# A change to a kernel

A Trainium2 kernel in raw Bass for eight cores. Each change is traced through the code before it is run; then its result is given, and at the end why.

## The inputs

From the reference program:

~~~python
kernel_name = 'mk_sandwich_d1_jaxref_4096_1839da'
def setup_inputs(seed: int = 0):
    np.random.seed(seed)
    _w = jnp.asarray
    def _L0_attn_setup():
        import math
        import jax, jax.numpy as jnp
        import numpy as np
        NUM_HEADS = 32
        HIDDEN = 4096
        HEAD_DIM = HIDDEN // NUM_HEADS
        NEG_INF = -1e+30
        def _alibi_slopes(n: int) -> jnp.ndarray:
            cp2 = 2 ** math.floor(math.log2(n))
            base = 2.0 ** (-2.0 ** (-(math.log2(cp2) - 3)))
            slopes = base ** np.arange(1, cp2 + 1, dtype=np.float64)
            if cp2 != n:
                extra_base = 2.0 ** (-2.0 ** (-(math.log2(2 * cp2) - 3)))
                rem = min(cp2, n - cp2)
                extra = extra_base ** np.arange(1, 1 + 2 * rem, 2, dtype=np.float64)
                slopes = np.concatenate([slopes, extra])
            return jnp.asarray(slopes, dtype=jnp.float32)
        key = jax.random.key(seed)
        k1, k2, k3 = jax.random.split(key, 3)
        B, S = (2, 2048)
        hidden_states = jax.random.normal(k1, (B, S, HIDDEN), dtype=jnp.float32)
        Wqkv = jax.random.normal(k2, (HIDDEN, NUM_HEADS * HEAD_DIM + 2 * HEAD_DIM), dtype=jnp.float32) * 0.02
        Wo = jax.random.normal(k3, (HIDDEN, HIDDEN), dtype=jnp.float32) * 0.02
        return {'hidden_states': hidden_states, 'Wqkv': Wqkv, 'Wo': Wo}
    _L0_attn_in = _L0_attn_setup()
    def _L0_ffn_setup():
        import jax, jax.numpy as jnp
        import numpy as np
        import math
        D = 4096
        TOKENS = (4, 2048)
        P = 0.8
        def conn_dense(kernel, x):
            w = jnp.where(kernel, jnp.asarray(1.0, x.dtype), jnp.asarray(-1.0, x.dtype))
            return x @ w
        def ei_dense(x, kernel, scale, p):
            in_dim = x.shape[-1]
            ne = round(in_dim * p)
            x_exc = x[..., :ne]
            x_inh = x[..., ne:]
            xx = jnp.concatenate([x_exc, -p / (1.0 - p) * x_inh], axis=-1)
            return scale * conn_dense(kernel, xx)
        key = jax.random.key(seed)
        ks = jax.random.split(key, 4)
        x = jax.random.normal(ks[0], (*TOKENS, D), dtype=jnp.float32)
        k0 = jax.random.bernoulli(ks[1], 0.5, (D, D))
        k1 = jax.random.bernoulli(ks[2], 0.5, (D, D))
        k2 = jax.random.bernoulli(ks[3], 0.5, (D, D))
        s = jnp.asarray(1.0 / math.sqrt(D), dtype=jnp.float32)
        return {'x': x, 'k0': k0, 's0': s, 'k1': k1, 's1': s, 'k2': k2, 's2': s}
    _L0_ffn_in = _L0_ffn_setup()
    _d = {
        "L0_attn_hidden_states": _L0_attn_in["hidden_states"],
        "L0_attn_Wqkv": _L0_attn_in["Wqkv"],
        "L0_attn_Wo": _L0_attn_in["Wo"],
        "L0_ffn_k0": _L0_ffn_in["k0"],
        "L0_ffn_s0": _L0_ffn_in["s0"],
        "L0_ffn_k1": _L0_ffn_in["k1"],
        "L0_ffn_s1": _L0_ffn_in["s1"],
        "L0_ffn_k2": _L0_ffn_in["k2"],
        "L0_ffn_s2": _L0_ffn_in["s2"],
    }
    _x0 = _d["L0_attn_hidden_states"]
    _d["L0_attn_hidden_states"] = jax.random.normal(jax.random.fold_in(jax.random.key(seed), 1), (8, 2048, 4096), dtype=_x0.dtype)
    del _x0
    return _d
~~~

## The kernel

This version passes the check below. Parts that the changes do not touch are left out, as marked.

~~~python
import math
import contextlib
import numpy as np
import ml_dtypes
import concourse.bass as bass
import concourse.mybir as mybir
from concourse.bass_utils import run_bass_kernel_spmd
F32 = mybir.dt.float32
BF16 = mybir.dt.bfloat16
U8 = mybir.dt.uint8
U32 = mybir.dt.uint32
F8 = mybir.dt.float8e4
AF = mybir.ActivationFunctionType
ALU = mybir.AluOpType
D = 4096
# ... lines 16 to 32 left out
KIB = 512
GA, GB, QO = 0, 56 * KIB, 112 * KIB
XN = 56 * KIB
G0 = 80 * KIB
Y0 = (40 * KIB, 48 * KIB, 88 * KIB, 96 * KIB)
RAW = (32 * KIB, 36 * KIB, 71 * KIB, 75 * KIB)
CODE = tuple((40 + 4 * n) * KIB for n in range(4))
MADE = tuple((56 + 5 * n) * KIB for n in range(3))
HP = 28 * KIB
SLOT = 4 * KIB
# ... lines 43 to 48 stand in the diff
SLOPES = _slopes()
def _tier(h):
    if h < 4:
# ... lines 52 to 88 left out
LN_AT = {("wo", 0): (0, 1), ("qkv", 1): (1, 0), ("wo", 1): (0, 2),
# ... lines 90 to 97 left out
LN_ORDER = {0: (0, 1, 2, 3), 1: (0, 2, 1, 3), 2: (0, 1, 2, 3)}
BASE, EVAB, QB, JB = {}, {}, {}, {}
_n = _ea = _q = _j3 = 0
for _st in ORDER:
    BASE[_st], EVAB[_st], QB[_st], JB[_st] = _n, _ea, _q, _j3
# ... lines 103 to 110 left out
XUSE = [(0, 0, tl) for tl in range(4)]
# ... lines 112 to 121 left out
X_POOL = ([(1, 3, tl) for tl in LN_ORDER[1]]
          + [(2, 2, tl) for tl in range(4)] + [(2, 3, tl) for tl in range(4)])
def x_queue(use):
    return 1 if use in X_POOL else 0
def x_count(use, kind=None):
    same = [x for x in XUSE[4:] if x_queue(x) == x_queue(use)
            and kind in (None, x[0])]
    return same.index(use) + 1
# ... lines 130 to 154 left out
def zrow(kind, i, tl):
    return 4 * LNI[kind, i] + LN_ORDER[kind].index(tl)
# ... lines 157 to 166 left out
N_UNITS = 96
# ... lines 168 to 191 left out
def t_slots(stage):
    if stage[0] == "wo":
        if stage in LN2_AT:
            return [15 + 5 * n for n in range(4)], [13 + 5 * n for n in range(4)]
        return [6 + 6 * n for n in range(4)], [4 + 6 * n for n in range(4)]
    if stage[0] == "qkv":
        return [7 + 7 * n for n in range(4)], [5 + 7 * n for n in range(4)]
    return [6 + 6 * n for n in range(4)], [4 + 6 * n for n in range(4)]
def build_program():
# ... lines 201 to 203 left out
    wo_h = nc.dram_tensor("wo", [32, 128, D], F32, kind="ExternalInput").ap()
    k_h = [nc.dram_tensor(f"k{n}", [32, 128, D], U8, kind="ExternalInput").ap()
# ... lines 206 to 214 left out
    w8_h = [nc.dram_tensor(f"w8_{n}", [112, 128, 2048], U8, kind="Internal").ap()
            for n in range(3)]
    wqb_h = nc.dram_tensor("wqb", [34, 128, D], BF16, kind="Internal").ap()
    wob_h = nc.dram_tensor("wob", [32, 128, D], BF16, kind="Internal").ap()
# ... lines 219 to 222 left out
    big = sbt("big", [128, 144 * KIB], BF16)
# ... lines 224 to 226 left out
    xf = sbt("xf", [128, D], F32)
# ... lines 228 to 244 left out
    c1 = sbt("c1", [128, 4, 4], F32)
    bnf = sbt("bnf", [128, 4, 8, 6], F32)
    mvf = sbt("mvf", [128, 4, 2], F32)
    rsf = sbt("rsf", [128, 4], F32)
    rss = sbt("rss", [128, 4], F32)
    cc = sbt("cc", [128, 4], F32)
    cm = sbt("cm", [128, 4], F32)
# ... lines 252 to 255 left out
    def sem(name):
        return ctx.enter_context(nc.semaphore(name))
# ... lines 258 to 261 left out
    sPc = sem("sPc")
# ... lines 263 to 279 left out
    sTr = sem("sTr")
    sTev = sem("sTev")
    sXL = [[sem("sXLS0"), sem("sXLS1")], [sem("sXLP0"), sem("sXLP1")]]
# ... lines 283 to 285 left out
    sO2 = sem("sO2")
    sOUT = [[sem("sOUTS0"), sem("sOUTS1")], [sem("sOUTP0"), sem("sOUTP1")]]
    sWB = [sem(f"sWB{n}") for n in range(NS)]
    sRaw = [sem(f"sRaw{n}") for n in range(4)]
    sCode = sem("sCode")
    sUsed = sem("sUsed")
    sMade = sem("sMade")
    sCSt = [sem(f"sCSt{n}") for n in range(4)]
    sMSt = [sem(f"sMSt{n}") for n in range(3)]
    sE0 = sem("sE0")
    sE1 = sem("sE1")
    sY0 = sem("sY0")
# ... lines 298 to 303 stand in the diff
    AN = tmp[:, 2304:2816].bitcast(BF16).rearrange("p (a t n) -> p a t n", a=2, t=4)
    def piece(n):
        return ring[:, (n % NS) * 1024:(n % NS) * 1024 + 1024]
# ... lines 307 to 310 left out
    def qf(h):
        return big[:, QO + h * TB:QO + (h + 1) * TB]
    def xn_moving(c):
        return big[:, XN:XN + 4 * D].rearrange("p (t f) -> p t f", t=4)[
            :, :, c * 128:(c + 1) * 128]
    def xn_tile(tl, c):
        lo = XN + tl * D + c * 128
# ... lines 318 to 321 left out
    def op_tile(base, slot, hp, c):
        lo = base + hp * HP + slot * SLOT + c * 128
        return big[:, lo:lo + 128]
    def op_half(base, slot, hp):
        lo = base + hp * HP + slot * SLOT
        return big[:, lo:lo + SLOT]
    def ytm(i, tl, lo, hi):
        return big[:, y_off(i, tl) + lo:y_off(i, tl) + hi]
    def y3tm(i, tl, lo, hi):
        return big[:, y3_off(i, tl) + lo:y3_off(i, tl) + hi]
    def zn(kind, i, tl):
        lo = ZNO[tl % 2] if kind == 0 else y_off(i, tl)
        return big[:, lo:lo + D]
    def t_dst(kind, i, tl, r):
        if kind == 0:
            lo = XN + tl * D + r * 1024
        elif i == 0:
            lo = tl * D + r * 1024
        else:
            slot = (0, 3)[tl // 2] if r < 2 else (1, 2)[tl // 2]
            lo = h_base(i) + (tl % 2) * HP + slot * SLOT + (r % 2) * 1024
# ... lines 343 to 350 stand in the diff
    def code(u):
        return big[:, CODE[u % 4]:CODE[u % 4] + 4 * KIB].bitcast(U32)
    def code8(u):
        return big[:, CODE[u % 4]:CODE[u % 4] + 4 * KIB].bitcast(F8)
    def made(u):
        return big[:, MADE[u % 3]:MADE[u % 3] + 5 * KIB].bitcast(U32)
    def x0_moving(c):
        return big[:, 0:4 * D].rearrange("p (t f) -> p t f", t=4)[
            :, :, c * 128:(c + 1) * 128]
    def chunk0(base, c):
        return big[:, base + c * TB:base + (c + 1) * TB]
# ... lines 362 to 369 left out
    class Once:
# ... lines 371 to 373 left out
        def wait_ge(self, s, v):
            if v > self.seen.get(id(s), 0):
                self.seen[id(s)] = v
                self.e.wait_ge(s, v)
    def w8_unit(u, lo, hi):
        n, uu = u // 32, u % 32
        if n < 2:
            rows = w8_h[n][(uu // 2) * 7:(uu // 2) * 7 + 7]
        else:
            rows = w8_h[n].rearrange("(j k q) p f -> j k q p f", j=4, k=7)[
# ... lines 384 to 389 stand in the diff
                    in_=code(u)[:, 0:512].bitcast(U8).rearrange(
                        "p (k f) -> p k f", k=2)).then_inc(sCSt[u % 4], 16)
    def made_store(e, u):
        e.wait_ge(sMade, u + 1)
        e.dma_start(out=w8_unit(u, 0, 5),
                    in_=made(u).bitcast(U8).rearrange("p (k f) -> p k f", k=5)
                    ).then_inc(sMSt[u % 3], 16)
    def all_stored(e):
        for n in range(4):
            e.wait_ge(sCSt[n], 16 * (N_UNITS // 4))
        for n in range(3):
            e.wait_ge(sMSt[n], 16 * (N_UNITS // 3))
# ... lines 402 to 405 left out
    def x_load(e, use):
        kind, i, tl = use
        u = XI[use]
        r0 = i * TB + tl * 128
        src = x1_h if kind == 2 else x_h
        for hf in range(2):
            before = XUSE[u - 1]
            if before[0] < 2:
# ... lines 414 to 427 stand in the diff
        for hf in range(2):
            if kind == 1:
                e.wait_ge(sX1, 2 * N1[use] + hf + 1)
                e.dma_start(out=x1_h[r0:r0 + 128, hf * 2048:(hf + 1) * 2048],
                            in_=xf[:, hf * 2048:(hf + 1) * 2048]
                            ).then_inc(sX1S[x_queue(use)][hf], 16)
# ... lines 434 to 440 stand in the diff
            @blk.sync
            def _(sy):
                for dst, src in ((idt[:], id_h), (onr[:], onr_h),
                                 (tri[:], tri_h), (cs[:], cs_h), (eb[:], eb_h),
                                 (sv1[:], sv_h)):
                    sy.dma_start(out=dst, in_=src).then_inc(sCon, 16)
# ... lines 447 to 462 left out
        with nc.Block() as blk:
            @blk.gpsimd
            def _(gp):
                gw = Once(gp)
                def ring_load(stage):
                    kind, i = stage
                    for m in range(NPIECES[stage]):
                        n = BASE[stage] + m
# ... lines 471 to 473 left out
                        else:
                            src = (wob_h if i else wo_h)[p]
                        if n >= NS:
                            gw.wait_ge(sPc, n - NS + 1)
                            if n - NS < BACK:
                                gp.wait_ge(sWB[n % NS], 16 * back_count(n - NS))
                        gp.dma_start(out=piece(n), in_=src[:, q * 1024:(q + 1) * 1024]
                                     ).then_inc(sW[1][n % NS], 16)
                ring_load(("qkv", 0))
# ... lines 483 to 507 stand in the diff
                    gp.wait_ge(sOUT[1][hf], 16 * 8)
            @blk.sync
            def _(sy):
                sw = Once(sy)
                def ring_load(stage):
                    kind, i = stage
                    layer = FFN.index(kind)
                    for m in range(112):
                        n = BASE[stage] + m
                        sw.wait_ge(sPc, n - NS + 1)
# ... lines 518 to 523 left out
                def write_back(stage, p):
                    dst = wqb_h[QKV_ORDER[p]]
                    for q in range(4):
                        n = BASE[stage] + 4 * p + q
                        sy.wait_ge(sW[1][n % NS], 16 * LAND[n][1])
                        sy.dma_start(out=dst[:, q * 1024:(q + 1) * 1024],
                                     in_=piece(n)).then_inc(sWB[n % NS], 16)
                for tl in range(4):
                    for hf in range(2):
                        sy.dma_start(
                            out=row((0, 0, tl))[:, hf * 2048:(hf + 1) * 2048],
                            in_=x_h[tl * 128:tl * 128 + 128,
                                    hf * 2048:(hf + 1) * 2048]
                            ).then_inc(sRow[tl], 16)
                for p in range(34):
                    write_back(("qkv", 0), p)
                    if p == 5:
                        x_load(sy, (0, 1, 0))
                for tl in range(1, 4):
                    x_load(sy, (0, 1, tl))
                x_load(sy, (1, 0, LN_ORDER[1][0]))
                for n, tl in enumerate(LN_ORDER[1]):
# ... lines 546 to 555 stand in the diff
                        x_load(sy, (2, 0, 0))
                x_store(sy, (2, 0, 0))
                all_stored(sy)
                for stage in ORDER[6:]:
# ... lines 560 to 564 left out
                    if stage in LN_AT:
                        k, li = LN_AT[stage]
                        uses += [(k, li, tl) for tl in LN_ORDER[k]]
                    for use in uses:
                        if use not in X_POOL and use != (2, 0, 0):
# ... lines 570 to 572 left out
            def _(t):
# ... lines 574 to 611 left out
                def att(i, j):
# ... lines 613 to 624 left out
                    bank(S0 + g % 2)
                    t.matmul(pb[S0 + g % 2][:, 0:wd],
                             KT[:, kt * 128:(kt + 1) * 128],
# ... lines 628 to 638 stand in the diff
                            m = t.transpose(pt[b][:, c, :],
                                            src[:, (r * 8 + c) * 128:
# ... lines 641 to 652 stand in the diff
                        b = p % 2
                        bank(b)
                        if p == 1:
                            for q in range(4):
                                landed(BASE[stage] + 4 * p + q)
                            for tl in range(4):
                                for c in range(32):
                                    n = BASE[stage] + 4 * p + c // 8
# ... lines 661 to 665 left out
                                    if tl == 3 and c % 8 == 7:
                                        m.then_inc(sPc, 1)
                        else:
                            out = pb[b][:, :].rearrange("p (t n) -> p t n", t=4)
                            for c in range(32):
                                n = BASE[stage] + 4 * p + c // 8
# ... lines 672 to 676 left out
                                             start=(c == 0), stop=(c == 31))
                                if c % 8 == 7:
                                    m.then_inc(sPc, 1)
# ... lines 680 to 689 stand in the diff
                        for g in range(4):
                            p = 4 * s + g
                            if s == 0:
                                tw.wait_ge(sATv, i * NH + 8 * (g + 1))
                            for tl in range(4):
# ... lines 695 to 697 left out
                                for ii in range(8):
                                    c = g * 8 + ii
                                    n = BASE[stage] + 4 * p + ii // 2
# ... lines 701 to 705 left out
                                        piece(n)[:, (ii % 2) * 512:(ii % 2 + 1) * 512],
                                        start=(c == 0), stop=(c == 31))
                                    if tl == 3 and ii % 2 == 1:
# ... lines 709 to 715 stand in the diff
                    if k == 0 and c == 0:
                        tw.wait_ge(sOp, 3 * (q0 + 12) + 3)
                    if k == 0 and c > 12:
# ... lines 719 to 725 left out
                def hidden(stage, src, q0, due, ai, off):
                    for p in range(16):
                        q = QB[stage] + p
                        a, b, g = (ROT[(q + x) % 3] for x in range(3))
                        for k in range(7):
# ... lines 731 to 739 left out
                            for c in range(16):
# ... lines 741 to 748 left out
                                if c == 15:
                                    m.then_inc(sPc, 1)
# ... lines 751 to 760 left out
                def plain_hidden(layer, src, due, ai):
                    for p in range(16):
                        for o in range(2):
# ... lines 764 to 766 left out
                            for x in range(32):
# ... lines 768 to 780 left out
                                if o == 1 and x % 16 == 15:
                                    m.then_inc(sUsed, 1)
# ... lines 783 to 788 left out
                def plain_last():
                    for j in range(4):
                        for kq in range(8):
                            u = 64 + 8 * j + kq
                            tw.wait_ge(sCode, u + 1)
                            for b in range(8):
# ... lines 795 to 809 left out
                                if b == 7:
                                    m.then_inc(sUsed, 1)
# ... lines 812 to 815 left out
                def last(i, src, q0):
                    stage = ("f3", i)
                    for j in range(4):
                        jj = JB[stage] + j
                        grp = [G3[(jj + x) % 3] for x in range(3)]
                        for k in range(7):
# ... lines 822 to 825 left out
                            for q4 in range(4):
                                n = BASE[stage] + 28 * j + 4 * k + q4
                                landed(n)
                                for r in range(2):
                                    if q4 == 0 and k == 3:
                                        tw.wait_ge(sM23, 2 * jj + r + 1)
                                    if q4 == 0 and k > 3:
                                        tw.wait_ge(sV3, 12 * jj + 2 * (k - 4) + r + 1)
                                    for ii in range(4):
                                        c = 4 * q4 + ii
                                        if j == 0 and r == 0:
                                            ready(stage, k, c, q0)
                                        m = t.matmul(
                                            pb[bks[r]][:, :],
                                            op_tile(src, SLOT_OF[k], r, c),
                                            piece8(n)[:, ii * 512:(ii + 1) * 512],
                                            start=(c == 0 and k in (0, 1, 2, 6)),
# ... lines 843 to 852 stand in the diff
                for stage in ORDER:
                    kind, i = stage
                    if kind == "qkv":
# ... lines 856 to 860 left out
                    elif stage == ("f1", 0):
                        tw.wait_ge(sTev, 4 * (zrow(1, 0, 3) + 1))
# ... lines 863 to 865 left out
                    elif stage == ("f3", 0):
# ... lines 867 to 879 left out
            def _(v):
                vw = Once(v)
                def codes(u):
                    vw.wait_ge(sRaw[u % 4], 16 * (u // 4 + 1))
                    if u == 0:
                        vw.wait_ge(sTr, 4 * (zrow(1, 0, 3) + 1))
                    if u >= 4:
                        vw.wait_ge(sUsed, u - 3)
                        vw.wait_ge(sCSt[u % 4], 16 * (u // 4))
# ... lines 889 to 891 left out
                def unit_sums(u):
# ... lines 893 to 895 left out
                    if u == 0:
                        vw.wait_ge(sPc, BASE["f1", 0])
                    if u >= 3:
                        vw.wait_ge(sMSt[u % 3], 16 * (u // 3))
# ... lines 900 to 920 left out
                    v.scalar_tensor_tensor(o5[:, 2:4, :], o5[:, 2:4, :], 6,
                                           r4[:, 2:4, :],
                                           ALU.logical_shift_left, ALU.bitwise_xor
                                           ).then_inc(sMade, 1)
# ... lines 925 to 931 left out
                def plain_out(tile):
                    layer, p = tile // 32, tile % 32 // 2
                    vw.wait_ge(sUsed, 2 * (tile // 2) + 2)
# ... lines 935 to 943 left out
                def plain_stats(j, b):
                    vw.wait_ge(sY0, 8 * j + b + 1)
# ... lines 946 to 956 left out
                def normalise(use):
                    kind, i, tl = use
                    L = zrow(*use)
                    vw.wait_ge(sRs, RQ["x", kind, i, tl] + 1)
                    if L > 1:
                        vw.wait_ge(sTr, 4 * (L - 1))
# ... lines 963 to 965 left out
                def landed_row(use):
                    if XI[use] < 4:
                        vw.wait_ge(sRow[use[2]], 32)
                    else:
                        for hf in range(2):
                            vw.wait_ge(sXL[x_queue(use)][hf], 16 * x_count(use))
# ... lines 972 to 987 left out
                def ln1(i):
                    vw.wait_ge(sRs, RQ["y", i] + 1)
                    v.scalar_tensor_tensor(c1[:, i, :], mvy[:, :, 0], -1.0,
                                           rsy[:, :], ALU.mult, ALU.mult)
                    for n, tl in enumerate(LN_ORDER[1]):
                        use = (1, i, tl)
                        landed_row(use)
                        for hf in range(2):
                            lo, hi = hf * 2048, (hf + 1) * 2048
                            v.scalar_tensor_tensor(
                                xf[:, lo:hi], ytm(i, tl, lo, hi),
                                rsy[:, tl:tl + 1], xf[:, lo:hi],
                                ALU.mult, ALU.add).then_inc(sX1, 1)
# ... lines 1001 to 1006 left out
                        if n == 2 and i > 0:
                            vw.wait_ge(sTev, 4 * (zrow(1, i, 2) + 1))
                            sums(i, 0)
                            yield
                    if i > 0:
                        vw.wait_ge(sTev, 4 * (zrow(1, i, 3) + 1))
                        sums(i, 1)
                        yield
                def ln2(i):
                    vw.wait_ge(sRs, RQ["f", i] + 1)
                    v.tensor_scalar(rss[:, :], rsf[:, :], svec[:, 2:3], None, ALU.mult)
                    v.drain()
# ... lines 1019 to 1035 stand in the diff
                                            ).then_inc(sO2, 1)
                            yield
                def att_side(i, j):
                    steps = att_steps(i)
                    n = len(steps)
                    if j < n:
                        h, kt = steps[j]
                        g = ATT_BASE[i] + j
                        if kt >= 4 * i:
                            vw.wait_ge(sST, g + 1)
                            v.tensor_tensor(pb[S0 + g % 2][:, 0:128],
                                            pb[S0 + g % 2][:, 0:128],
                                            tri[:], ALU.add).then_inc(sMSK, 1)
                    if 2 <= j < n + 2 and steps[j - 2][1] in (4 * i + 1, 4 * i + 3):
# ... lines 1050 to 1052 left out
                        vw.wait_ge(sPV, ATT_BASE[i] + j - 1)
                        if hh >= 2:
                            vw.wait_ge(sAT, hh - 1)
# ... lines 1056 to 1063 left out
                    if 6 <= j < n + 6 and steps[j - 6][1] == 4 * i + 3:
                        h = steps[j - 6][0]
                        vw.wait_ge(sAT, i * NH + h + 1)
# ... lines 1067 to 1069 left out
                def hidden(stage, dst, p, k):
# ... lines 1071 to 1079 left out
                    vw.wait_ge(sPc, BASE[stage] + 7 * p + k + 1)
                    if k == 1:
                        vw.wait_ge(sM2, q + 1)
                        v.tensor_tensor(e, half(b), e, ALU.add).then_inc(sVd, 1)
                    if k == 2:
                        vw.wait_ge(sVd, 6 * q + 1)
# ... lines 1086 to 1090 left out
                    if k == 4:
                        vw.wait_ge(sVd, 6 * q + 3)
# ... lines 1093 to 1097 left out
                    if k == 5:
                        v.tensor_tensor(tt, half(g), f, ALU.add).then_inc(sVd, 1)
# ... lines 1100 to 1103 left out
                    if k == 6:
                        v.tensor_tensor(c22, half(a), e2, ALU.add).then_inc(sVd, 1)
# ... lines 1106 to 1119 left out
                def last(i, j, k):
# ... lines 1121 to 1124 left out
                    lo, hi = j * 512, j * 512 + 512
                    if k == 0:
                        return
                    vw.wait_ge(sPc, BASE[stage] + 28 * j + 4 * k + 4)
                    for r in range(2):
                        ps = pb[bks[r]][:, :]
                        e, e2, f = (t512(n, r) for n in range(3))
                        if k == 1:
                            vw.wait_ge(sM23, 2 * jj + r + 1)
                            v.tensor_tensor(e, ps, e, ALU.add).then_inc(sV3, 1)
                        if k == 2:
                            vw.wait_ge(sV3, 12 * jj + r + 1)
                            v.tensor_tensor(e2, ps, e, ALU.subtract).then_inc(sV3, 1)
                        if k == 3:
                            v.tensor_tensor(f, ps, e, ALU.subtract)
                            v.tensor_copy(y3tm(i, r, 2048 + lo, 2048 + hi), ps
                                          ).then_inc(sV3, 1)
                        if k == 4:
                            vw.wait_ge(sV3, 12 * jj + 2 + r + 1)
                            v.tensor_tensor(e2, ps, e2, ALU.add)
                            v.tensor_copy(y3tm(i, 2 + r, lo, hi), ps).then_inc(sV3, 1)
                        if k == 5:
                            vw.wait_ge(sV3, 12 * jj + 4 + r + 1)
                            v.tensor_tensor(y3tm(i, r, lo, hi), ps, f, ALU.add
                                            ).then_inc(sV3, 1)
                        if k == 6:
# ... lines 1151 to 1162 stand in the diff
                        v.bn_stats(bny[:, tl, s, :],
                                   ytm(stage[1], tl, s * 512, (s + 1) * 512))
                def whole_stats(st, mv):
# ... lines 1166 to 1187 left out
                            tile = t if kind == "f1" else 32 + t
# ... lines 1189 to 1255 left out
            def _(s):
                sw = Once(s)
                def rstd(key, var, dst):
                    sw.wait_ge(sMv, RQ[key] + 1)
# ... lines 1260 to 1263 left out
                    else:
                        s.activation(lnx[:, 0:n], var, AF.Ln, bias=cst[:, 0:1])
# ... lines 1266 to 1268 left out
                def rstd_row(kind, i, tl):
                    L = zrow(kind, i, tl)
                    rstd(("x", kind, i, tl), mvx[:, L % 2, 1:2],
                         rsx[:, L % 2:L % 2 + 1])
                def t_evac(kind, i, tl):
                    L = zrow(kind, i, tl)
                    for r in range(4):
                        sw.wait_ge(sTr, 4 * L + r + 1)
# ... lines 1277 to 1290 stand in the diff
                    qs, wd, subs = _subtiles(h, i, kt)
                    g = ATT_BASE[i] + j
                    sw.wait_ge(sST, g + 1)
                    if kt >= 4 * i:
                        sw.wait_ge(sMSK, diag_count(i) + 4 * h + kt - 4 * i + 1)
                    if g >= 4:
                        sw.wait_ge(sPV, g - 3)
                    for off, w, delta in subs:
                        col = EB_COLS[h, delta]
                        m = s.activation(PT[:, g % 4, off:off + w],
                                         pb[S0 + g % 2][:, off:off + w],
                                         AF.Exp, bias=eb[:, col:col + 1], scale=SCALE)
                    m.then_inc(sEXP, 1)
                def plain_out(tile):
                    layer, p = tile // 32, tile % 32 // 2
                    sw.wait_ge(sHalf, tile // 2 + 1)
# ... lines 1307 to 1309 left out
                for tl in range(4):
                    rstd_row(0, 0, tl)
                    t_evac(0, 0, tl)
                due, ai = {}, None
                for stage in ORDER:
                    kind, i = stage
                    if kind == "qkv":
                        due = att_due(0) if i == 0 else {}
                        for p in range(34):
# ... lines 1319 to 1324 stand in the diff
                                m = s.activation(KT[:, i * TB:(i + 1) * TB],
                                                 ps[:, :], AF.Identity)
                            elif p == 1:
                                m = s.activation(
                                    Vb[:, 4 * i:4 * i + 4, 0:128],
                                    ps[:, :].rearrange("p (a b) -> p a b", b=128),
                                    AF.Identity)
                            else:
                                m = s.activation(qf(p - 2), ps[:, :], AF.Identity)
# ... lines 1334 to 1336 left out
                            beside(stage, p)
# ... lines 1338 to 1343 left out
                            tile = t if kind == "f1" else 32 + t
# ... lines 1345 to 1350 left out
                    elif kind == "f3" and i == 0:
                        for j in range(4):
                            for b in range(8):
                                if b < 7:
                                    sw.wait_ge(sL0, 7 * j + b + 1)
                                else:
                                    sw.wait_ge(sUsed, 64 + 8 * j + 8)
                                o, tl = b // 4, b % 4
                                lo = (4 * o + j) * 512
                                s.activation(y3tm(0, tl, lo, lo + 512), pb[b][:, :],
                                             AF.Identity).then_inc(sY0, 1)
                        all_stored(s)
                    elif kind in ("f1", "f2"):
# ... lines 1364 to 1368 left out
                        off = 0 if kind == "f1" else 112
                        for m in range(112):
                            for e in range(4):
                                for j in due.get((off + m, e), []):
                                    if j < len(att_steps(ai)):
                                        exps(ai, j)
                            if m % 7 == 0:
                                q = QB[stage] + m // 7
                                sw.wait_ge(sPc, BASE[stage] + m + 1)
                                s.activation(t256(0), half(ROT[q % 3]), AF.Identity
                                             ).then_inc(sM2, 1)
                    elif kind == "wo":
# ... lines 1381 to 1386 stand in the diff
                                        b = (4 * sl + tl) % 6
                                        s.activation(
                                            ytm(i, tl, sl * 512, sl * 512 + 512),
                                            pb[b][:, :], AF.Identity).then_inc(sEvA, 1)
                                if p == 0 and stage in LN2_AT:
                                    rstd(("f", LN2_AT[stage]), mvf[:, :, 1], rsf[:, :])
                                beside(stage, p)
                    else:
                        for m in range(28):
                            if m % 7 == 0:
                                jj = JB[stage] + m // 7
                                sw.wait_ge(sPc, BASE[stage] + 4 * m + 4)
                                sw.wait_ge(sVd, 6 * QB["f2", i] + 96)
                                for r in range(2):
                                    s.activation(t512(0, r), pb[G3[jj % 3][r]][:, :],
# ... lines 1402 to 1409 stand in the diff
    onesrow = np.ones((1, 128), dtype=np.float32)
    pp = np.arange(128)
    tri = np.where(pp[:, None] > pp[None, :], np.float32(NEG),
# ... lines 1413 to 1416 left out
def _by_features(w):
    nf = w.shape[1] // 128
    return np.ascontiguousarray(
        w.reshape(32, 128, nf, 128).transpose(2, 1, 0, 3)).reshape(nf, 128, D)
def _by_slices(w):
    return np.ascontiguousarray(
        w.reshape(4, 8, 128, 8, 512).transpose(3, 0, 2, 1, 4)).reshape(32, 128, D)
# ... lines 1424 to 1452 left out
~~~

## The check

Each version is built for the chip and then run in the instruction-level simulator with its race detector on. The run must end, and the outputs must be finite and agree with the reference within bounds. A version can fail by a data race, a semaphore race, a deadlock, NaN or inf, wrong values, a read of memory that it has not written, or a refusal by the build. The simulator fills memory that was never written with NaN and refuses most reads of bytes that still belong to an earlier tile.

## Change 1, to the kernel above

~~~diff
--- before.py
+++ after.py
@@ -43,6 +43,7 @@
 SLOT_OF = (0, 2, 4, 1, 3, 6, 5)
 ZNO = (GA, GA + 28 * KIB)
 ROW_AT = (None, QO, QO + 16 * KIB, GA + 8 * KIB)
+END_AT = (None, QO, QO + 16 * KIB, GA + 32 * KIB)
 def _slopes():
     base = 2.0 ** (-2.0 ** (-(math.log2(32) - 3)))
     return [float(np.float32(base ** (h + 1))) for h in range(NH)]
@@ -298,6 +299,8 @@
     sL0 = sem("sL0")
     sCpO = sem("sCpO")
     sHalf = sem("sHalf")
+    sTail = sem("sTail")
+    sEnd = [sem(f"sEnd{n}") for n in range(4)]
     ring8 = ring[:, :].bitcast(F8)
     ringu = ring[:, :].bitcast(U8)
     PT = tmp[:, 1280:2304].bitcast(BF16).rearrange("p (a n) -> p a n", a=4)
@@ -343,8 +346,9 @@
         return big[:, lo:lo + 1024]
     def row(use):
         kind, i, tl = use
-        if (kind, i) == (0, 0) and tl:
-            return big[:, ROW_AT[tl]:ROW_AT[tl] + 2 * D].bitcast(F32)
+        if (kind, i) in ((0, 0), (2, 3)) and tl:
+            lo = (ROW_AT if kind == 0 else END_AT)[tl]
+            return big[:, lo:lo + 2 * D].bitcast(F32)
         return xf[:, :]
     def raw(u):
         return big[:, RAW[u % 4]:RAW[u % 4] + 4 * KIB].bitcast(U32)
@@ -384,6 +388,15 @@
                 uu // 8, :, (uu % 8) // 2]
         at = (uu % 2) * 1024
         return rows[lo:hi, :, at:at + 1024].rearrange("k p f -> p k f")
+    def raw_load(e, u):
+        if u == 0:
+            e.wait_ge(sTr, 4 * (zrow(0, 1, 3) + 1))
+        if u == 2:
+            e.wait_ge(sPc, BASE["f1", 0])
+        if u >= 4:
+            e.wait_ge(sMade, u - 3)
+        e.dma_start(out=raw(u).bitcast(U8), in_=k_h[u // 32][u % 32]
+                    ).then_inc(sRaw[u % 4], 16)
     def code_store(e, u):
         e.wait_ge(sCode, u + 1)
         e.dma_start(out=w8_unit(u, 5, 7),
@@ -414,14 +427,15 @@
                 e.wait_ge(sZN, zrow(*before) + 1)
             if before[0] == 1:
                 e.wait_ge(sX1S[x_queue(before)][hf], 16 * x_count(before, 1))
-            if before[0] == 2:
+            if before[0] == 2 and before[1] < 3:
                 e.wait_ge(sOUT[x_queue(before)][hf], 16 * x_count(before, 2))
             if kind == 2:
                 spill = (1, i, tl)
                 e.wait_ge(sX1S[x_queue(spill)][hf], 16 * x_count(spill, 1))
-            e.dma_start(out=xf[:, hf * 2048:(hf + 1) * 2048],
+            e.dma_start(out=row(use)[:, hf * 2048:(hf + 1) * 2048],
                         in_=src[r0:r0 + 128, hf * 2048:(hf + 1) * 2048]
-                        ).then_inc(sXL[x_queue(use)][hf], 16)
+                        ).then_inc(sEnd[tl] if (kind, i) == (2, 3)
+                                   else sXL[x_queue(use)][hf], 16)
     def x_store(e, use):
         kind, i, tl = use
         r0 = i * TB + tl * 128
@@ -434,7 +448,7 @@
             if kind == 2:
                 e.wait_ge(sO2, 2 * N2[use] + hf + 1)
                 e.dma_start(out=out_h[r0:r0 + 128, hf * 2048:(hf + 1) * 2048],
-                            in_=xf[:, hf * 2048:(hf + 1) * 2048]
+                            in_=row(use)[:, hf * 2048:(hf + 1) * 2048]
                             ).then_inc(sOUT[x_queue(use)][hf], 16)
     with ctx:
         with nc.Block() as blk:
@@ -483,25 +497,23 @@
                 ring_load(("wo", 0))
                 written_back(gp, BACK)
                 ring_load(("qkv", 1))
-                gp.wait_ge(sTr, 4 * (zrow(0, 1, 3) + 1))
-                for u in range(N_UNITS):
-                    if u == 2:
-                        gw.wait_ge(sPc, BASE["f1", 0])
-                    if u >= 4:
-                        gp.wait_ge(sMade, u - 3)
-                    gp.dma_start(out=raw(u).bitcast(U8), in_=k_h[u // 32][u % 32]
-                                 ).then_inc(sRaw[u % 4], 16)
-                    if u % 3 == 2:
-                        gp.dma_start(out=wob_h[u // 3], in_=wo_h[u // 3]
-                                     ).then_inc(sCpO, 16)
+                for c in range(32):
+                    gw.wait_ge(sUsed, 2 * c + 1 if c < 30 else 60)
+                    gp.dma_start(out=wob_h[c], in_=wo_h[c]).then_inc(sCpO, 16)
                 gp.wait_ge(sCpO, 16 * 32)
                 ring_load(("wo", 1))
                 ring_load(("qkv", 2))
                 ring_load(("wo", 2))
                 ring_load(("qkv", 3))
                 ring_load(("wo", 3))
-                for use in X_POOL:
+                for use in X_POOL[:8]:
                     x_load(gp, use)
+                    x_store(gp, use)
+                for use in X_POOL[8:]:
+                    if use == (2, 3, 3):
+                        gw.wait_ge(sPc, BASE["f3", 3])
+                    x_load(gp, use)
+                for use in X_POOL[8:]:
                     x_store(gp, use)
                 for hf in range(2):
                     gp.wait_ge(sOUT[0][hf], 16 * 8)
@@ -546,10 +558,17 @@
                     x_store(sy, (1, 0, tl))
                     if n < 3:
                         x_load(sy, (1, 0, LN_ORDER[1][n + 1]))
+                    if n == 2:
+                        raw_load(sy, 0)
+                        raw_load(sy, 1)
+                raw_load(sy, 2)
+                raw_load(sy, 3)
                 code_store(sy, 0)
                 code_store(sy, 1)
                 for u in range(N_UNITS):
                     made_store(sy, u)
+                    if u + 4 < N_UNITS:
+                        raw_load(sy, u + 4)
                     if u + 2 < N_UNITS:
                         code_store(sy, u + 2)
                     if u == N_UNITS - 12:
@@ -628,11 +647,11 @@
                              qf(h)[:, qs:TB],
                              start=True, stop=True).then_inc(sST, 1)
                     free[S0 + g % 2] = (sEXP, g + 1)
-                def transposes(kind, i, tl):
+                def transposes(kind, i, tl, quarters=range(4)):
                     L = zrow(kind, i, tl)
                     tw.wait_ge(sZN, L + 1)
                     src = zn(kind, i, tl)
-                    for r in range(4):
+                    for r in quarters:
                         b = T0 + r % 2
                         bank(b)
                         for c in range(8):
@@ -641,12 +660,12 @@
                                                 (r * 8 + c + 1) * 128], idt[:])
                         m.then_inc(sTr, 1)
                         free[b] = (sTev, 4 * L + r + 1)
-                def beside(stage, p):
+                def beside(stage, p, r):
                     if stage in LN_AT:
                         kind, i = LN_AT[stage]
                         for n, slot in enumerate(t_slots(stage)[0]):
                             if slot == p:
-                                transposes(kind, i, LN_ORDER[kind][n])
+                                transposes(kind, i, LN_ORDER[kind][n], (r,))
                 def qkv(i, due):
                     stage = ("qkv", i)
                     for p in range(34):
@@ -680,10 +699,11 @@
                                 if c % 4 == 3 and c < 31:
                                     for j in due.get((p, c // 4), []):
                                         att(0, j)
+                                if c % 8 == 7:
+                                    beside(stage, p, c // 8)
                         for j in due.get((p, 7), []):
                             att(0, j)
                         free[b] = (sEvA, EVAB[stage] + p + 1)
-                        beside(stage, p)
                 def wo(i):
                     stage = ("wo", i)
                     for s in range(8):
@@ -709,7 +729,7 @@
                                         m.then_inc(sPc, 1)
                                 if g == 3:
                                     free[b] = (sEvA, EVAB[stage] + 4 * s + tl + 1)
-                            beside(stage, p)
+                                beside(stage, p, tl)
                 def ready(stage, k, c, q0):
                     if q0 is None:
                         return
@@ -843,10 +863,10 @@
                                             stop=(c == 15),
                                             skip_group_check=True)
                                 m.then_inc(sPc, 1)
+                                beside(stage, 7 * j + k, q4)
                             if k > 3:
                                 for r in range(2):
                                     free[bks[r]] = (sV3, 12 * jj + 2 * (k - 1) + r + 1)
-                            beside(stage, 7 * j + k)
                 for tl in range(4):
                     transposes(0, 0, tl)
                 due, ai = {}, None
@@ -1019,17 +1039,26 @@
                     v.scalar_tensor_tensor(cm[:, :], mvf[:, :, 0], -1.0,
                                            rss[:, :], ALU.mult, ALU.mult)
                     v.drain()
-                    v.tensor_tensor(cc[:, :], cm[:, :], c1[:, i, :], ALU.add)
+                    m = v.tensor_tensor(cc[:, :], cm[:, :], c1[:, i, :], ALU.add)
+                    if i == 3:
+                        m.then_inc(sTail, 1)
                     v.drain()
                     for tl in range(4):
                         use = (2, i, tl)
                         for hf in range(2):
-                            vw.wait_ge(sXL[x_queue(use)][hf], 16 * x_count(use))
+                            if i == 3:
+                                vw.wait_ge(sEnd[tl], 32)
+                            else:
+                                vw.wait_ge(sXL[x_queue(use)][hf], 16 * x_count(use))
                             lo, hi = hf * 2048, (hf + 1) * 2048
-                            v.scalar_tensor_tensor(
-                                xf[:, lo:hi], y3tm(i, tl, lo, hi),
-                                rss[:, tl:tl + 1], xf[:, lo:hi],
+                            part = row(use)[:, lo:hi]
+                            m = v.scalar_tensor_tensor(
+                                part, y3tm(i, tl, lo, hi),
+                                rss[:, tl:tl + 1], part,
                                 ALU.mult, ALU.add)
+                            if i == 3:
+                                m.then_inc(sTail, 1)
+                                continue
                             v.drain()
                             v.tensor_scalar(xf[:, lo:hi], xf[:, lo:hi],
                                             cc[:, tl:tl + 1], None, ALU.add
@@ -1151,12 +1180,13 @@
                             vw.wait_ge(sV3, 12 * jj + 6 + r + 1)
                             v.tensor_tensor(y3tm(i, 2 + r, 2048 + lo, 2048 + hi),
                                             ps, e2, ALU.add).then_inc(sV3, 1)
-                    if k == 6:
+                    done = {3: ((0, 4 + j), (1, 4 + j)), 4: ((2, j), (3, j)),
+                            5: ((0, j), (1, j)), 6: ((2, 4 + j), (3, 4 + j))}.get(k, ())
+                    if done:
                         v.drain()
-                        for tl in range(4):
-                            for s in (j, 4 + j):
-                                v.bn_stats(bnf[:, tl, s, :],
-                                           y3tm(i, tl, s * 512, (s + 1) * 512))
+                    for tl, s in done:
+                        v.bn_stats(bnf[:, tl, s, :],
+                                   y3tm(i, tl, s * 512, (s + 1) * 512))
                 def slice_stats(stage, s):
                     for tl in range(4):
                         vw.wait_ge(sEvA, EVAB[stage] + 4 * s + tl + 1)
@@ -1277,14 +1307,17 @@
                         s.activation(
                             t_dst(kind, i, tl, r).rearrange("p (c n) -> p c n", n=128),
                             pt[T0 + r % 2][:, :, :], AF.Identity).then_inc(sTev, 1)
+                def turned(stage, p):
+                    if stage in LN_AT:
+                        kind, i = LN_AT[stage]
+                        for n, tl in enumerate(LN_ORDER[kind]):
+                            if t_slots(stage)[0][n] == p:
+                                t_evac(kind, i, tl)
                 def beside(stage, p):
                     if stage in LN_AT:
                         kind, i = LN_AT[stage]
-                        slots, rows = t_slots(stage)
                         for n, tl in enumerate(LN_ORDER[kind]):
-                            if slots[n] == p:
-                                t_evac(kind, i, tl)
-                            if rows[n] == p:
+                            if t_slots(stage)[1][n] == p:
                                 rstd_row(kind, i, tl)
                 def exps(i, j):
                     h, kt = att_steps(i)[j]
@@ -1319,6 +1352,7 @@
                             for e in range(8):
                                 for j in due.get((p, e), []):
                                     exps(0, j)
+                            turned(stage, p)
                             sw.wait_ge(sPc, BASE[stage] + 4 * p + 4)
                             ps = pb[p % 2]
                             if p == 0:
@@ -1381,6 +1415,7 @@
                         for sl in range(8):
                             for g in range(4):
                                 p = 4 * sl + g
+                                turned(stage, p)
                                 if g == 3:
                                     sw.wait_ge(sPc, BASE[stage] + 4 * p + 4)
                                     for tl in range(4):
@@ -1402,8 +1437,16 @@
                                                  AF.Identity).then_inc(sM23, 1)
                             if m == 0 and stage == ("f3", 2):
                                 rstd(("y", 3), mvy[:, :, 1], rsy[:, :])
+                            turned(stage, m)
                             beside(stage, m)
                 rstd(("f", 3), mvf[:, :, 1], rsf[:, :])
+                sw.wait_ge(sTail, 1)
+                for tl in range(4):
+                    for hf in range(2):
+                        part = row((2, 3, tl))[:, hf * 2048:(hf + 1) * 2048]
+                        sw.wait_ge(sTail, 2 + 2 * tl + hf)
+                        s.activation(part, part, AF.Identity, bias=cc[:, tl:tl + 1]
+                                     ).then_inc(sO2, 1)
     return nc
 def _consts():
     ident = np.eye(128, dtype=ml_dtypes.bfloat16)
~~~

### Trace

1. Hunks in order.
 - END_AT: new row places at QO, QO+16 KIB, GA+32 KIB.
 - New semaphores sTail and sEnd[0..3].
 - `row()` maps (2,3,tl>0) into `big`.
 - New helper `raw_load`.
 - `x_load`/`x_store` use `row(use)`; (2,3) loads count on sEnd[tl].
 - gpsimd loses the raw loads; wob copies are paced on sUsed; the last four row loads precede their stores.
 - sync gains the raw loads.
 - PE transposes run one quarter at a time in qkv, wo and f3.
 - DVE `ln2(3)` leaves the cc add to ScalarE.
 - bn_stats are spread over k=3..6.
 - ScalarE `turned` runs before the evacuation, and a tail of eight activations is added.

2. raw loads. The removed block held `sTr >= 4*(zrow(0,1,3)+1)`, `sPc >= BASE["f1",0]` at u=2 and `sMade >= u-3`. `raw_load` holds all three. RAW[0] is 32..36 KIB and overlaps ZNO[1] (28..36 KIB), which the sTr wait covers. RAW[2] is 71..75 KIB inside XN (56..88), which the sPc wait covers. Does gpsimd's later work need those waits? It writes only DRAM wob and ring pieces, which have their own.

3. Can sync now starve itself? At u=0: `made_store(0)` waits sMade 1, then raw_load(4) with the same bound, then code_store(2) waits sCode 3, needing raw 2, issued before the loop. At u=40: made_store(40), raw_load(44) needs sMade 41, code_store(42) needs raw 42, issued at u=38. codes(42) needs sUsed 39 and sCSt of unit 38, stored at u=36. unit_sums(40) needs made_store(37). The last raw load is unit 95 at u=91. Each wait points backwards. At u=84 `x_load(sy,(2,0,0))` intervenes; its printed waits concern kind-1 spills stored before the loop by sync itself. The `before[0] < 2` wait is a sZN row already normalised. No cycle.

4. wob copies. sUsed thresholds are 1,3,..,59,60,60. `plain_hidden` gives 2 increments per p, 32 per layer, so 60 is reached in layer 1. All 32 rows are copied and `sCpO, 16*32` gates ring_load(("wo",1)). That ring load may now start before f3 0. Its pieces wait sPc n-NS+1. The printed plain stages work from `code8` in `big`; some of their lines are left out.

5. Row loads. (2,3,0) goes to xf after the sOUT wait for before=(2,2,3). For tl=1..3 the wait is skipped since before[1]==3, and each has its own buffer. Is QO (112..144 KIB) free then? gpsimd reaches these loads only after x_store of (2,2,3), which waits sO2, hence after DVE finished ln2(2). `rstd(("y", 3), ...)` at m==0 of f3 2 shows that wo 3 precedes f3 2, so its reads of QO are done, transitively through sEvA. No attention for a later block refills QO. A y3(2) placed there would also have been read.

6. GA+32..48 KIB for (2,3,3) is gated by `gw.wait_ge(sPc, BASE["f3", 3])`, all f2 3 matmuls complete. f3 3 reads one 56 KIB group and puts y3 somewhere. The wait makes sense if f2 3 read GA and f3 3 reads GB, with y3(3) below 32 KIB. `h_base` and `y3_off` are left out, so this cannot be confirmed; nothing printed contradicts it.

7. Counts. sEnd[tl] gets 2×16=32, and DVE waits 32. No other wait counts (2,3) on sXL; they are last in the pool, so earlier counts hold. The final `sOUT[1][hf], 16*8` covers eight pool stores; no intermediate wait stands while the last four fly. This respects the Trainium skill's DMA page, which warns about partial counts with several DMAs on one semaphore.

8. The tail. sTail is 1 after cc, then 2+2·tl+hf per half: (0,0) is 2, (3,1) is 9. ScalarE waits the same numbers before each in-place activation. cc is complete at 1. sO2 passes from DVE to ScalarE, but ScalarE's first increment follows sTail, after all DVE sO2 increments, so the x_store thresholds meet increments in order. The operands are fp32 SBUF with a [128,1] bias: legal. `continue` skips the yields; the generator just ends sooner, its driver being unseen.

9. Transposes. Order within a row is unchanged: bank T0+r%2, with free set to sTev 4L+r+1. Quarter 2 needs quarter 0 evacuated. In qkv, p=7: PE issues r=0 after c=7, and r=2 at c=23 waits for ScalarE. ScalarE has evacuated p=6 and runs `turned` before its sPc wait, so it serves r=0 at once. Had `turned` stayed after the sPc wait, this would hang.

10. Does `exps` before `turned` hang? exps for e=7 would wait on work after r=2. But due is nonempty only for qkv 0 (`att_due(0) if i == 0 else {}`), whose rows are transposed up front by the initial `transposes(0, 0, tl)`. The printed LN_AT entries name qkv 1, not qkv 0. Slots 7,14,21,28 also avoid the p==1 branch, which has no `beside` call.

11. In wo, slot 15 has g=3: ScalarE does t_evac before evacuating slice 3. Slice 3 uses banks 12..15 mod 6 = 0,1,2,3; banks 2 and 3 wait for slice 2, evacuated at p=11. The row was due from rstd at p=13, before slice 3's stats are needed. The DVE loop is left out, but the two-piece gap argues against a cycle. In f3, slots 6,12,18,24: PE at k=3 (m=24) needs sM23, given at m=21; DVE does not wait on t_evac there.

12. `t_evac` runs up to a piece earlier. Its destinations must already avoid the stage's operands, since qkv reads XN for every p and f3 rereads src for every j; no new overlap comes from the shift. The interleaved transposes use banks apart from the open groups, so their bit clearing (a bank-wide effect, per the Trainium skill's PSUM page) misses the sums.

13. bn_stats. k=3 writes y3tm(r, 2048+lo): (0,4+j),(1,4+j). k=4 writes (2+r, lo): (2,j),(3,j). k=5: (0,j),(1,j). k=6: (2,4+j),(3,4+j). The dictionary matches each, a drain precedes, and no later k rewrites them. All 8 slices per row are filled over j=0..3.

14. Weighing: no fault is found in the printed lines. The riskiest access is the load into GA+32 KIB beside y3(3), resting on the sPc BASE["f3",3] wait and an unseen offset; next is the quarter interleave, closed by `turned` ahead of the sPc wait. A pass is the forecast; a data race on the end rows would be the likeliest failure.

Verdict before the run: it passes the check (chance of passing: 77 in 100).

### Result

The version passed the check. It also gave the right result on a Trainium2 chip.

## Why change 1 passed

A near version failed with a semaphore race:

~~~text
SemaphoreRace: DVE (I-51454) waits for semaphore $145 sXLP0 >= 144, which can be met by Pool (I-2480) (incremented it to 144) and also by Pool (I-2494) (incremented it to 192): on hardware the wait may pass after either.
~~~

From that version to this one:

~~~diff
--- before.py
+++ after.py
@@ -301,4 +301,5 @@
     sHalf = sem("sHalf")
     sTail = sem("sTail")
+    sEnd = [sem(f"sEnd{n}") for n in range(4)]
     ring8 = ring[:, :].bitcast(F8)
     ringu = ring[:, :].bitcast(U8)
@@ -434,5 +435,6 @@
             e.dma_start(out=row(use)[:, hf * 2048:(hf + 1) * 2048],
                         in_=src[r0:r0 + 128, hf * 2048:(hf + 1) * 2048]
-                        ).then_inc(sXL[x_queue(use)][hf], 16)
+                        ).then_inc(sEnd[tl] if (kind, i) == (2, 3)
+                                   else sXL[x_queue(use)][hf], 16)
     def x_store(e, use):
         kind, i, tl = use
@@ -1045,5 +1047,8 @@
                         use = (2, i, tl)
                         for hf in range(2):
-                            vw.wait_ge(sXL[x_queue(use)][hf], 16 * x_count(use))
+                            if i == 3:
+                                vw.wait_ge(sEnd[tl], 32)
+                            else:
+                                vw.wait_ge(sXL[x_queue(use)][hf], 16 * x_count(use))
                             lo, hi = hf * 2048, (hf + 1) * 2048
                             part = row(use)[:, lo:hi]
~~~

It was easiest to break in the tail. gpsimd now issues the loads of (2,3,0) to (2,3,3) before any store, and no wait between them is for one of these loads to land; the last also waits on `gw.wait_ge(sPc, BASE["f3", 3])`, a matmul count. Several row loads can thus be in flight together, while `ln2(3)` consumes the rows one by one.

The near version counted them all on `sXL[1][hf]` with `16 * x_count(use)`. Eight pool uses come earlier, so (2,3,0) waits for 144, and the following three bring the count to 160, 176 and 192. The message has exactly this: a DVE wait for `sXLP0 >= 144`, met by a Pool increment to 144 and by one to 192, the latter the first half of (2,3,3), the twelfth pool use.

The rule is the Trainium skill's, on the DMA page: engines finish independently, so a later DMA's early completions can fill an earlier one's count; one semaphore per in-flight slot. The three hunks do that. `sEnd[tl]` receives only that row's two halves, 2 × 16 = 32, and `vw.wait_ge(sEnd[tl], 32)` asks for the whole total, so no other load can satisfy it. The eight earlier pool loads stay on `sXL`, each followed by its store before the next load. The near version on a chip: not run.

The trace in hindsight. Step 7 decided it: 2 × 16 = 32 on each `sEnd[tl]`, waited in full, with the partial-count warning of the DMA page cited. It did not say that the old `sXL` counts would have raced.

Two statements beside the cause were false. Step 2 says that gpsimd's later work writes only DRAM wob and ring pieces; it also loads the `X_POOL` rows into `xf` and `big`, which step 5 takes up, and stores rows to DRAM. Step 11 says that in f3 DVE does not wait on t_evac; `rstd(("y", 3), ...)` in f3 2 releases `ln1(3)`, whose rows can be transposed before f1 3 only beside f3 2, and `ln1` is printed with waits on `sTev` for `i > 0`. Neither led to a fault in this version.

Step 6 rested on the left-out `h_base` and `y3_off`, step 11 on the left-out DVE loop, and step 5 inferred stage order from one `rstd` line. The passing run, and the right result on the chip, settle that this version neither hung in the quarter interleave nor gave wrong values; the detector reported no race on the three new row places. The exact offsets remain unprinted.

To carry over. When loads that alternated with their stores are issued ahead together, check that each wait asks for the full total of its semaphore over the loads that may be in flight, or that each increment it does not count is ordered after the wait or after the increments it counts; a wait for part of a shared total with neither order needs a semaphore per slot.
